# A change to a kernel

A Trainium2 kernel in Tile. Each change is traced through the code before it is run; then its result is given, and at the end why.

## The inputs

The reference program's inputs, by name, type and shape:

~~~text
x: float32 [4, 512, 512]
ctx_1024: float32 [4, 512, 256]
L0_xattn_Wq: float32 [128, 256]
L0_xattn_bq: float32 [128]
L0_xattn_Wk: float32 [128, 256]
L0_xattn_bk: float32 [128]
L0_ffn_ln1_w: float32 [512]
L0_ffn_ln2_w: float32 [512]
L0_ffn_wq: float32 [512, 2048]
L0_ffn_wk: float32 [512, 2048]
L0_ffn_wv: float32 [512, 2048]
L0_ffn_wo: float32 [2048, 512]
L0_ffn_gate_w: float32 [16, 512]
L0_ffn_eg_w: float32 [16, 352, 512]
L0_ffn_eu_w: float32 [16, 352, 512]
L0_ffn_ed_w: float32 [16, 512, 352]
L0_ffn_sg_w: float32 [704, 512]
L0_ffn_su_w: float32 [704, 512]
L0_ffn_sd_w: float32 [512, 704]
~~~

## The kernel

This version passes the check below.

~~~python
import math
from contextlib import ExitStack
import concourse.bass as bass
import concourse.tile as tile
from concourse import mybir
from concourse.masks import make_identity
from concourse._compat import with_exitstack
F16 = mybir.dt.float16
F32 = mybir.dt.float32
I32 = mybir.dt.int32
U32 = mybir.dt.uint32
AF = mybir.ActivationFunctionType
ALU = mybir.AluOpType
AX = mybir.AxisListType
P = 128
B, S, D = 4, 512, 512
T = B * S
C = D // P
NT = S // P
CC = 256 // P
H, HD = 16, 128
G = 8
HG = H // G
GW = HG * HD
E, K, I = 16, 6, 352
SI = 704
G2 = 2 * I
IP = 3 * P
SR = SI - 5 * P
SCAP = 6
XN = 8
ON = 61
LB = T // P
NS = E * SCAP
XB = XN * P + 1
YX = XB + NS * P
WS = 256.0
HS = 16.0
VS = 64.0
PS = 4096.0
GS = 8.0
LAG = 1
MLAG = 2
PSC = 1.0 / (HS * WS)
@with_exitstack
def xattn_moe_block_kernel(ctx: ExitStack, tc: tile.TileContext, x, ctxT, wqkx, bqk, ln1, ln2,
                           wqk, wv, wo, gate, ew0, ew1, ed, sgu, sd, out, stop=None):
    nc = tc.nc
    const = ctx.enter_context(tc.tile_pool(name="const", bufs=1))
    hpool = ctx.enter_context(tc.tile_pool(name="hpool", bufs=4))
    dram = ctx.enter_context(tc.tile_pool(name="dram", bufs=1, space=bass.MemoryType.DRAM))
    psum = ctx.enter_context(tc.tile_pool(name="psum", bufs=1, space=bass.MemoryType.PSUM))
    NB = dict(a=2, s=4, w=2)
    def bank(tag, name):
        return psum.tile([P, 512], F32, tag=tag, name=name, bufs=NB[tag])
    def split(hi, lo, src, scale):
        nc.scalar.activation(hi, src, AF.Copy, scale=scale)
        nc.vector.scalar_tensor_tensor(lo, src, scale, hi, ALU.mult, ALU.subtract)
    def split1(hi, lo, src):
        nc.scalar.activation(hi, src, AF.Copy)
        nc.vector.tensor_tensor(lo, src, hi, ALU.subtract)
    def mm3(o, terms, start=True, stop=True):
        n = len(terms)
        for j, (lh, ll, rh, rl) in enumerate(terms):
            nc.tensor.matmul(o, lh, rh, start=start and j == 0, stop=False)
            nc.tensor.matmul(o, lh, rl, start=False, stop=False)
            nc.tensor.matmul(o, ll, rh, start=False, stop=stop and j == n - 1)
    def flip(o, i):
        return nc.sync.dma_start_transpose(out=o, in_=i)
    def after(ins, first):
        tc.add_manual_dep(ins.ins, first.ins.name,
                          mybir.DependencyInfo(mybir.DependencyClass.NoSync, mybir.DependencyReason.DATA),
                          reason="order on the queue")
    mhalf = const.tile([P, NT], F32, name="mhalf")
    nc.vector.memset(mhalf, -0.5)
    def rsqrt(o, v, eps):
        n = o.shape[1]
        nc.vector.tensor_scalar(o, v, eps, None, ALU.add)
        nc.gpsimd.tensor_tensor(o, o, mhalf[:, :n], ALU.pow)
    ident = const.tile([P, P], F32, name="ident")
    make_identity(nc, ident)
    big16 = const.tile([P, P], F16, name="big16")
    nc.vector.tensor_scalar(big16, ident, 32768.0, None, ALU.mult)
    tri = const.tile([P, P], F32, name="tri")
    neg16 = const.tile([P, P], F16, name="neg16")
    nc.gpsimd.memset(tri, 1.0)
    nc.gpsimd.affine_select(out=tri, in_=tri, pattern=[[1, P]], compare_op=ALU.is_gt, fill=0.0,
                            base=0, channel_multiplier=-1)
    nc.vector.tensor_scalar(neg16, tri, -60000.0, None, ALU.mult)
    su = const.tile([P, P], F16, name="su")
    nc.vector.tensor_copy(su, tri)
    onesm = const.tile([P, P], F16, name="onesm")
    nc.vector.memset(onesm, 1.0)
    ones16 = const.tile([1, S], F16, name="ones16")
    nc.vector.memset(ones16, 16.0)
    ln2b = const.tile([P, D], F32, name="ln2b")
    nc.sync.dma_start(ln2b, ln2.partition_broadcast(P))
    nc.vector.tensor_scalar(ln2b, ln2b, HS, None, ALU.mult)
    ioi = const.tile([P, E], I32, name="ioi")
    nc.gpsimd.iota(ioi, pattern=[[1, E]], base=0, channel_multiplier=0)
    ioe = const.tile([P, E], F32, name="ioe")
    nc.vector.tensor_copy(ioe, ioi)
    kp1 = const.tile([P, K], F32, name="kp1")
    nc.vector.tensor_scalar(kp1, ioe[:, :K], 1.0, None, ALU.add)
    ebase = const.tile([P, E], F32, name="ebase")
    nc.vector.tensor_scalar(ebase, ioe, float(T), None, ALU.mult)
    tokid = const.tile([P, B * NT], I32, name="tokid")
    nc.gpsimd.iota(tokid, pattern=[[P, B * NT]], base=0, channel_multiplier=1)
    iop = const.tile([P, 1], F32, name="iop")
    nc.vector.tensor_copy(iop, tokid[:, 0:1])
    hid_d = [dram.tile([P, NT, D], F32, name=f"hid_d{b}") for b in range(B)]
    x1_d = [dram.tile([P, NT, D], F32, name=f"x1_d{b}") for b in range(B)]
    wqk_d = [dram.tile([P, 2048], F16, name=f"wqk_d{h}") for h in range(H)]
    wv_d = [dram.tile([P, 8 * GW], F16, name=f"wv_d{g}") for g in range(G)]
    wo_d = [dram.tile([P, 2 * HG * D], F16, name=f"wo_d{g}") for g in range(G)]
    h2_d = dram.tile([T + 1, 2 * D], F16, name="h2_d")
    r_d = [dram.tile([P, NT, D], F32, name=f"r_d{b}") for b in range(B)]
    l_d = dram.tile([(E * LB + 1) * P, 1], I32, name="l_d")
    y_d = dram.tile([YX + (ON - XN) * P, D], F32, name="y_d")
    dumi = const.tile([P, E * LB + 1], I32, name="dumi")
    nc.vector.memset(dumi, T)
    nc.gpsimd.dma_start(l_d.rearrange("(p n) o -> p (n o)", p=P), dumi)
    zrow = const.tile([1, 2 * D], F16, name="zrow")
    nc.vector.memset(zrow, 0.0)
    nc.gpsimd.dma_start(h2_d[T:T + 1, :], zrow)
    nc.gpsimd.dma_start(y_d[XN * P:XB, :], zrow.bitcast(F32))
    g32 = const.tile([P, C * E], F32, name="g32")
    nc.sync.dma_start(g32, gate)
    gtp = const.tile([P, 2, C, E], F16, name="gtp")
    gtf = gtp.rearrange("p a c e -> p a (c e)")
    split(gtf[:, 0], gtf[:, 1], g32, WS)
    cw = const.tile([P, B * NT, K], F32, name="cw")
    tid = const.tile([P, B * NT, K], F32, name="tid")
    slot = const.tile([P, B * NT, K], F32, name="slot")
    slotu = const.tile([P, B * NT, K], U32, name="slotu")
    macc = const.tile([P, E], F16, name="macc0")
    nc.vector.memset(macc, 0.0)
    scat = []
    hT = [None] * B
    h2T = [None] * B
    rp = ctx.enter_context(tc.tile_pool(name="rp", bufs=1))
    bctx = ctx.enter_context(ExitStack())
    def bpool(name, bufs=2):
        return bctx.enter_context(tc.tile_pool(name=name, bufs=bufs, reuse_waits="tile"))
    actx = ctx.enter_context(ExitStack())
    ap_ = actx.enter_context(tc.tile_pool(name="ap", bufs=1, side="right", reuse_waits="tile"))
    at_ = actx.enter_context(tc.tile_pool(name="at", bufs=2, side="right", reuse_waits="tile"))
    asm = actx.enter_context(tc.tile_pool(name="asm", bufs=4, side="right", reuse_waits="tile"))
    stg = bpool("stg")
    wp = bpool("wp")
    wg = bpool("wg")
    hq = bpool("hq")
    vp = bpool("vp")
    he = bpool("he")
    ht = bpool("ht")
    bsm = bpool("bsm", 5)
    xp = bpool("xp")
    x2p = bpool("x2p", 1)
    ln1b = ap_.tile([P, D], F32, name="ln1b")
    nc.sync.dma_start(ln1b, ln1.partition_broadcast(P))
    nc.vector.tensor_scalar(ln1b, ln1b, HS, None, ALU.mult)
    wx32 = at_.tile([P, 2 * CC * P], F32, tag="f32", name="wx32")
    nc.sync.dma_start(wx32, wqkx.rearrange("p a c d -> p (a c d)"))
    wxp = ap_.tile([P, 2, 2 * CC * P], F16, name="wxp")
    split(wxp[:, 0], wxp[:, 1], wx32, WS)
    bx32 = at_.tile([1, 2 * P], F32, tag="f32", name="bx32")
    nc.sync.dma_start(bx32, bqk)
    bxp = ap_.tile([1, 2, 2 * P], F16, name="bxp")
    split(bxp[:, 0], bxp[:, 1], bx32, WS)
    def norm(src, scale, eps):
        st = asm.tile([P, 6], F32, name="st")
        nc.vector.bn_stats(st, src)
        mv = asm.tile([P, 2], F32, name="mv")
        nc.vector.bn_aggr(mv, st)
        rs = asm.tile([P, 1], F32, name="rs")
        rsqrt(rs, mv[:, 1:2], eps)
        if scale != 1.0:
            nc.vector.tensor_scalar(rs, rs, scale, None, ALU.mult)
        nb = asm.tile([P, 1], F32, name="nb")
        nc.vector.scalar_tensor_tensor(nb, mv[:, 0:1], -1.0, rs, ALU.mult, ALU.mult)
        return rs, nb
    def xattn(b):
        ct32 = ap_.tile([P, CC, S], F32, name="ct32")
        nc.sync.dma_start(ct32, ctxT[b])
        xt = ap_.tile([P, NT, D], F32, name="xt")
        nc.sync.dma_start(xt, x[b].rearrange("(t p) d -> p t d", p=P))
        ctp = ap_.tile([P, 2, CC, S], F16, name="ctp")
        split(ctp[:, 0], ctp[:, 1], ct32, HS)
        qk = []
        for a in range(2):
            ps = bank("a", f"xq{b}_{a}")
            w0 = [a * CC * P + c * P for c in range(CC)]
            mm3(ps, [(wxp[:, 0, w0[c]:w0[c] + P], wxp[:, 1, w0[c]:w0[c] + P],
                      ctp[:, 0, c, :], ctp[:, 1, c, :]) for c in range(CC)], stop=False)
            nc.tensor.matmul(ps, bxp[:, 0, a * P:(a + 1) * P], ones16, start=False, stop=False)
            nc.tensor.matmul(ps, bxp[:, 1, a * P:(a + 1) * P], ones16, start=False, stop=True)
            t = ap_.tile([P, 2, S], F16, name=f"xqk{a}")
            split(t[:, 0], t[:, 1], ps, PSC)
            qk.append(t)
        n = [0]
        def tmp(nm, dt):
            n[0] += 1
            f = dt is F32
            if b == 0 and n[0] // 2 % 2:
                return he.tile([P, S] if f else [P, NT, 2, P], dt, tag="pe3" if f else "pn3", name=nm)
            return at_.tile([P, S] if f else [P, NT, 2, P], dt, tag="f32" if f else "f16", name=nm)
        def pair(t):
            f = t.rearrange("p k a q -> p (k a q)")
            return f, f[:, :S], f[:, S:]
        yield
        lnp = ap_.tile([P, 2 * C, S], F16, name="lnp")
        ptp = ap_.tile([P, 2 * C, S], F16, name="ptp")
        for m in range(NT):
            ml = slice(m * P, (m + 1) * P)
            ps = bank("s", f"en{b}_{m}")
            mm3(ps, [(qk[0][:, 0, ml], qk[0][:, 1, ml], qk[1][:, 0], qk[1][:, 1])])
            nm = asm.tile([P, 1], F32, name="nm")
            nc.vector.tensor_reduce(nm, ps, AX.X, ALU.max, negate=True)
            pm = tmp("pm", F32)
            sm = asm.tile([P, 1], F32, name="sm")
            nc.scalar.activation(pm, ps, AF.Exp, bias=nm, accum_out=sm)
            rc = asm.tile([P, 1], F32, name="rc")
            nc.vector.reciprocal(rc, sm)
            nc.vector.tensor_scalar(rc, rc, PS, None, ALU.mult)
            pn, hi, lo = pair(tmp("pn", F16))
            split(hi, lo, pm, rc)
            flip(ptp[:, :, ml], pn)
            yield
            rs, nb = norm(xt[:, m, :], WS, 1e-5)
            lx = tmp("lx", F32)
            nc.gpsimd.tensor_scalar(lx, xt[:, m, :], rs, nb, ALU.mult, ALU.add)
            lh, hi, lo = pair(tmp("lh", F16))
            split1(hi, lo, lx)
            flip(lnp[:, :, ml], lh)
            yield
        hT[b] = hpool.tile([P, 2 * C, S], F16, tag="hT", name=f"hT{b}")
        for t in range(NT):
            ps = bank("w", f"xm{b}_{t}")
            tl = slice(t * P, (t + 1) * P)
            xv = xt[:, t, :]
            mm3(ps, [(lnp[:, c, tl], lnp[:, C + c, tl], ptp[:, c], ptp[:, C + c]) for c in range(C)])
            nc.vector.scalar_tensor_tensor(xv, ps, 1.0 / (WS * PS), xv, ALU.mult, ALU.add)
            nc.sync.dma_start(x1_d[b][:, t, :], xv)
            rs, nb = norm(xv, 1.0, 1e-5)
            yield
            hd = tmp("hd", F32)
            nc.gpsimd.tensor_scalar(hd, xv, rs, nb, ALU.mult, ALU.add)
            hh, hi, lo = pair(tmp("hh", F16))
            ms = asm.tile([P, 1], F32, name="ms")
            nc.scalar.activation(hi, hd, AF.Square, scale=1.0 / math.sqrt(D), accum_out=ms)
            nc.sync.dma_start(hid_d[b][:, t, :], hd)
            if stop == "A":
                nc.sync.dma_start(out[b, tl], hd)
            r3 = asm.tile([P, 1], F32, name="r3")
            rsqrt(r3, ms, 1e-6)
            yield
            hn = tmp("hn", F32)
            nc.vector.scalar_tensor_tensor(hn, hd, r3, ln1b, ALU.mult, ALU.mult)
            split1(hi, lo, hn)
            flip(hT[b][:, :, tl], hh)
            yield
    if stop == "A":
        for b in range(B):
            for _ in xattn(b):
                pass
        return
    for _ in xattn(0):
        pass
    shx = {}
    def shared_pool():
        actx.close()
        sp = ctx.enter_context(tc.tile_pool(name="sp", bufs=1, side="right", reuse_waits="tile"))
        shw = shx["w"] = sp.tile([P, 2, C * 2 * SI], F16, name="shw")
        sdw = shx["d"] = sp.tile([P, 2, 6 * D], F16, name="sdw")
        for j in range(0, C * 2 * SI, 1024):
            pieces.append((shw[:, :, j:min(j + 1024, C * 2 * SI)], sgu[:, j:min(j + 1024, C * 2 * SI)]))
        for j in range(0, 6 * D, 1024):
            pieces.append((sdw[:, :, j:j + 1024], sd[:, j:j + 1024]))
    def fetch(b, pool, tag, n, src, scr, nm):
        w = pool.tile([P, 2, n], F16, tag=tag, name=f"{nm}_{b}")
        if b > 0:
            nc.gpsimd.dma_start(w.rearrange("p a n -> p (a n)"), scr)
            return w
        st_ = stg.tile([P, 1024], F32, tag="st", name=f"{nm}_st")
        nc.sync.dma_start(st_[:, :n], src)
        split(w[:, 0], w[:, 1], st_[:, :n], WS)
        nc.gpsimd.dma_start(scr, w.rearrange("p a n -> p (a n)"))
        return w
    pieces = []
    def shared_weights():
        if pieces:
            dst, src = pieces.pop(0)
            st_ = stg.tile([P, 1024], F32, tag="st", name="shst")
            n = src.shape[1]
            nc.gpsimd.dma_start(st_[:, :n], src)
            split(dst[:, 0], dst[:, 1], st_[:, :n], WS)
    def scatter(n):
        while scat and n:
            tt, k = scat.pop(0)
            ins = nc.gpsimd.indirect_dma_start(
                out=l_d, out_offset=bass.IndirectOffsetOnAxis(ap=slotu[:, tt, k:k + 1], axis=0),
                in_=tokid[:, tt:tt + 1], in_offset=None)
            tc.declare_no_dep(ins.ins, group="scat", reason="the slots differ")
            tc.add_to_no_dep_group("scat", ins.ins)
            scats.append(ins)
            n -= 1
    scats = []
    zz = {}
    def route1(b, x2):
        ms = bsm.tile([P, NT], F32, name="rms")
        for t in range(NT):
            sq = xp.tile([P, D], F16, name="rsq", bufs=1)
            nc.scalar.activation(sq, x2[:, t, :], AF.Square, scale=1.0 / math.sqrt(D),
                                 accum_out=ms[:, t:t + 1])
        rr = bsm.tile([P, NT], F32, name="rrs")
        rsqrt(rr, ms, 1e-6)
        h2T[b] = hpool.tile([P, 2 * C, S], F16, tag="hT", name=f"h2T{b}")
        for t in range(NT):
            tt = b * NT + t
            tl = slice(t * P, (t + 1) * P)
            h2 = xp.tile([P, D], F32, name="h2", bufs=1)
            nc.vector.scalar_tensor_tensor(h2, x2[:, t, :], rr[:, t:t + 1], ln2b, ALU.mult, ALU.mult)
            h2p = xp.tile([P, 2 * D], F16, name="h2p")
            split1(h2p[:, :D], h2p[:, D:], h2)
            nc.sync.dma_start(h2_d[tt * P:(tt + 1) * P, :], h2p)
            zz["flip"] = flip(h2T[b][:, :, tl], h2p)
            x1t = xp.tile([P, D], F32, name="x1t", bufs=1)
            nc.sync.dma_start(x1t, x1_d[b][:, t, :])
            nc.gpsimd.tensor_tensor(x1t, x1t, x2[:, t, :], ALU.add)
            nc.sync.dma_start(r_d[b][:, t, :], x1t)
    def route2(b):
        lg = bank("w", f"lg{b}")
        for t in range(NT):
            tl = slice(t * P, (t + 1) * P)
            n = 0
            for c in range(C):
                for a in range(2):
                    for e in range(2):
                        nc.tensor.matmul(lg[:, t * E:(t + 1) * E], h2T[b][:, a * C + c, tl], gtp[:, e, c, :],
                                         start=n == 0, stop=n == 15)
                        n += 1
        bs = slice(b * NT, (b + 1) * NT)
        lgv = lg[:, :NT * E].rearrange("p (t e) -> p t e", e=E)
        mx = rp.tile([P, NT], F32, name="gmx", bufs=1)
        nc.vector.tensor_reduce(mx, lgv, AX.X, ALU.max)
        pr = rp.tile([P, NT, E], F32, name="gpr", bufs=1)
        nc.vector.tensor_tensor(pr, lgv, mx.unsqueeze(2).to_broadcast([P, NT, E]), ALU.subtract)
        nc.scalar.activation(pr, pr, AF.Exp, scale=PSC)
        sm = rp.tile([P, NT], F32, name="gsm", bufs=1)
        nc.vector.tensor_reduce(sm, pr, AX.X, ALU.add)
        rc = rp.tile([P, NT], F32, name="grc", bufs=1)
        nc.vector.reciprocal(rc, sm)
        nc.vector.tensor_tensor(pr, pr, rc.unsqueeze(2).to_broadcast([P, NT, E]), ALU.mult)
        v8 = rp.tile([P, NT, 8], F32, name="v8", bufs=1)
        i8 = rp.tile([P, NT, 8], U32, name="i8", bufs=1)
        for t in range(NT):
            nc.vector.max(v8[:, t, :], pr[:, t, :])
            nc.vector.max_index(i8[:, t, :], v8[:, t, :], pr[:, t, :])
        sv = rp.tile([P, NT], F32, name="gsv", bufs=1)
        nc.vector.tensor_reduce(sv, v8[:, :, :K], AX.X, ALU.add)
        rv = rp.tile([P, NT], F32, name="grv", bufs=1)
        nc.vector.reciprocal(rv, sv)
        ix = rp.tile([P, NT, K], F32, name="ix", bufs=1)
        nc.vector.tensor_copy(ix, i8[:, :, :K])
        oh = rp.tile([P, NT * K, E], F32, name="oh", bufs=1)
        nc.vector.tensor_tensor(
            oh, ix.rearrange("p t k -> p (t k)").unsqueeze(2).to_broadcast([P, NT * K, E]),
            ioe.unsqueeze(1).to_broadcast([P, NT * K, E]), ALU.is_equal)
        mf = rp.tile([P, NT, E], F32, name="mf", bufs=1)
        nc.vector.tensor_reduce(mf, oh.rearrange("p (t k) e -> p t e k", k=K), AX.X, ALU.add)
        mm = rp.tile([P, NT, E], F16, name="mm", bufs=1)
        nc.vector.tensor_copy(mm, mf)
        cs = mf
        for sft in (1, 2, 4, 8):
            nx = rp.tile([P, NT, E], F32, name="rcs", bufs=2)
            nc.vector.tensor_copy(nx[:, :, :sft], cs[:, :, :sft])
            nc.vector.tensor_tensor(nx[:, :, sft:], cs[:, :, sft:], cs[:, :, :E - sft], ALU.add)
            cs = nx
        nc.vector.tensor_tensor(cs, cs, mf, ALU.mult)
        nc.vector.tensor_tensor(pr, pr, rv.unsqueeze(2).to_broadcast([P, NT, E]), ALU.mult)
        zz[b] = oh, mm, cs, pr
    def route3(b):
        nonlocal macc
        oh, mm, cs, pr = zz[b]
        bs = slice(b * NT, (b + 1) * NT)
        rk = bank("w", f"rk{b}")
        for t in range(NT):
            o = rk[:, t * E:(t + 1) * E]
            nc.tensor.matmul(o, su, mm[:, t, :], start=True, stop=False)
            nc.tensor.matmul(o, onesm, macc, start=False, stop=True)
            m2 = const.tile([P, E], F16, name=f"macc{b}_{t}")
            nc.vector.tensor_tensor(m2, macc, mm[:, t, :], ALU.add)
            macc = m2
        rb = rp.tile([P, NT, E], F32, name="rb", bufs=1)
        nc.vector.tensor_tensor(rb, rk[:, :NT * E].rearrange("p (t e) -> p t e", e=E),
                                ebase.unsqueeze(1).to_broadcast([P, NT, E]), ALU.add)
        o4 = oh.rearrange("p (t k) e -> p t k e", k=K)
        w4 = rp.tile([P, NT * K, E], F32, name="w4", bufs=1)
        for t in range(NT):
            nc.vector.tensor_tensor(o4[:, t], cs[:, t, :].unsqueeze(1).to_broadcast([P, K, E]),
                                    kp1.unsqueeze(2).to_broadcast([P, K, E]), ALU.is_equal)
        for dst, val in ((slot, rb), (cw, pr)):
            for t in range(NT):
                nc.vector.tensor_tensor(w4[:, t * K:(t + 1) * K, :], o4[:, t],
                                        val[:, t, :].unsqueeze(1).to_broadcast([P, K, E]), ALU.mult)
            nc.vector.tensor_reduce(dst[:, bs, :].rearrange("p t k -> p (t k)"), w4, AX.X, ALU.add)
        nc.vector.tensor_tensor(w4, oh, ioe.unsqueeze(1).to_broadcast([P, NT * K, E]), ALU.mult)
        nc.vector.tensor_reduce(tid[:, bs, :].rearrange("p t k -> p (t k)"), w4, AX.X, ALU.add)
        nc.vector.tensor_copy(slotu[:, bs, :], slot[:, bs, :])
        for t in range(NT):
            for k in range(K):
                scat.append((b * NT + t, k))
    x2s, vts, aos, qks, pts = {}, {}, {}, {}, {}
    def values(b, g):
        hb = hT[b]
        wvt = fetch(b, wg, "wv", C * GW, wv[g], wv_d[g], f"wv{g}").rearrange("p a (c d) -> p a c d", c=C)
        vt = vts[b, g] = vp.tile([P, NT, 2, GW], F16, name="vt")
        for t in range(NT):
            tl = slice(t * P, (t + 1) * P)
            ps = bank("a", f"v{b}_{g}_{t}")[:, :GW]
            mm3(ps, [(hb[:, c, tl], hb[:, C + c, tl], wvt[:, 0, c], wvt[:, 1, c]) for c in range(C)])
            split(vt[:, t, 0], vt[:, t, 1], ps, VS * PSC)
    def queries(b, h):
        hb = hT[b]
        wt = fetch(b, wp, "wqk", 1024, wqk[h], wqk_d[h], f"wqk{h}").rearrange("p l (a c d) -> p l a c d", a=2, c=C)
        qk = qks[b, h] = []
        for a in range(2):
            ps = bank("a", f"qk{b}_{h}_{a}")
            mm3(ps, [(wt[:, 0, a, c], wt[:, 1, a, c], hb[:, c], hb[:, C + c]) for c in range(C)])
            t = hq.tile([P, 2, S], F16, tag=f"qk{a}", name=f"qkt{a}")
            split(t[:, 0], t[:, 1], ps, PSC * (4.0 / math.sqrt(HD) if a == 0 else 0.25))
            qk.append(t)
    def scores(b, h):
        qk = qks[b, h]
        pt = pts[b, h] = ht.tile([P, 2 * NT, S], F16, name="pt")
        for t in range(NT):
            w = (t + 1) * P
            tl = slice(t * P, w)
            ps = bank("s", f"sc{b}_{h}_{t}")
            nc.tensor.matmul(ps[:, :w], qk[0][:, 0, tl], qk[1][:, 0, :w], start=True, stop=False)
            nc.tensor.matmul(ps[:, :w], qk[0][:, 0, tl], qk[1][:, 1, :w], start=False, stop=False)
            nc.tensor.matmul(ps[:, :w], qk[0][:, 1, tl], qk[1][:, 0, :w], start=False, stop=False)
            nc.tensor.matmul(ps[:, tl], big16, neg16, start=False, stop=True)
            nm = bsm.tile([P, 1], F32, name="bnm")
            nc.vector.tensor_reduce(nm, ps[:, :w], AX.X, ALU.max, negate=True)
            pe = he.tile([P, w], F32, tag=f"pe{t}", name=f"pe{t}")
            sm = bsm.tile([P, 1], F32, name="bsum")
            nc.scalar.activation(pe, ps[:, :w], AF.Exp, bias=nm, accum_out=sm)
            rc = bsm.tile([P, 1], F32, name="brc")
            nc.vector.reciprocal(rc, sm)
            nc.vector.tensor_scalar(rc, rc, PS, None, ALU.mult)
            pn = he.tile([P, t + 1, 2, P], F16, tag=f"pn{t}", name=f"pn{t}")
            split(pn[:, :, 0], pn[:, :, 1], pe.rearrange("p (k q) -> p k q", q=P), rc)
            flip(pt[:, :2 * (t + 1), tl], pn.rearrange("p k a q -> p (k a q)"))
    def attend(b, h):
        g, hh = divmod(h, HG)
        vt, pt = vts[b, g], pts[b, h]
        if hh == 0:
            aos[b, g] = vp.tile([P, HG, 2, S], F16, name="ao")
        ao = aos[b, g]
        pv = bank("w", f"av{b}_{h}")
        hl = slice(hh * HD, (hh + 1) * HD)
        for k in range(NT):
            mm3(pv[:, k * P:], [(vt[:, k, 0, hl], vt[:, k, 1, hl], pt[:, 2 * k, k * P:],
                                 pt[:, 2 * k + 1, k * P:])], start=k == 0, stop=k == NT - 1)
        split(ao[:, hh, 0], ao[:, hh, 1], pv, 1.0 / PS)
    def project(b, g):
        if g == 0:
            x2s[b] = x2p.tile([P, NT, D], F32, name="x2")
            nc.gpsimd.dma_start(x2s[b], hid_d[b])
        ao, x2 = aos[b, g], x2s[b]
        wot = fetch(b, wg, "wo", HG * D, wo[g], wo_d[g], f"wo{g}").rearrange("p a (c d) -> p a c d", c=HG)
        for t in range(NT):
            tl = slice(t * P, (t + 1) * P)
            ps = bank("w", f"wo{b}_{g}_{t}")
            mm3(ps, [(ao[:, j, 0, tl], ao[:, j, 1, tl], wot[:, 0, j], wot[:, 1, j]) for j in range(HG)])
            nc.vector.scalar_tensor_tensor(x2[:, t, :], ps, 1.0 / (VS * WS), x2[:, t, :], ALU.mult, ALU.add)
    NH = B * H
    back = None
    for n in range(NH + LAG):
        if n < NH:
            b, h = divmod(n, H)
            if h == 0:
                back = xattn(b + 1) if b + 1 < B else None
                if b == B - 1:
                    shared_pool()
            queries(b, h)
            if h % HG == 0:
                values(b, h // HG)
        m = n - LAG
        if 0 <= m < NH:
            attend(*divmod(m, H))
        if n < NH:
            scores(*divmod(n, H))
        if 0 <= m < NH:
            b, h = divmod(m, H)
            if h % HG == HG - 1:
                project(b, h // HG)
            if h == H - 1:
                route1(b, x2s[b])
                if stop == "B":
                    nc.sync.dma_start(out[b].rearrange("(t p) d -> p t d", p=P), x2s[b])
        if m >= H:
            b, h = divmod(m - H, H)
            if h == 1:
                route2(b)
            elif h == 2:
                route3(b)
            scatter(2)
            shared_weights()
        if back is not None and n % H != H - 1:
            for _ in range(2):
                next(back, None)
        elif back is not None:
            for _ in back:
                pass
    if stop == "B":
        return
    bctx.close()
    st2 = ctx.enter_context(tc.tile_pool(name="st2", bufs=2, side="right", reuse_waits="tile"))
    accs = {}
    def residual(b):
        if b not in accs:
            pool = hpool if b else st2
            accs[b] = pool.tile([P, NT, D], F32, tag="hT", name=f"acc{b}", bufs=None if b else 1)
            nc.sync.dma_start(accs[b], r_d[b])
        return accs[b]
    shw, sdw = shx["w"], shx["d"]
    def shared(b, half):
        SH = S // 2
        cl = slice(half * SH, (half + 1) * SH)
        hs = st2.tile([P, 6, 2, SH], F16, name="hs")
        for ic in range(6):
            R = P if ic < 5 else SR
            def proj(ps, a):
                o0 = ic * 8 * P + a * C * P
                mm3(ps, [(shw[:, 0, o0 + c * P:o0 + (c + 1) * P], shw[:, 1, o0 + c * P:o0 + (c + 1) * P],
                          h2T[b][:, c, cl], h2T[b][:, C + c, cl]) for c in range(C)])
            sg = st2.tile([P, SH], F32, name="ssg")
            hf = st2.tile([P, SH], F32, name="shf")
            pg = bank("a", f"sg{b}_{half}_{ic}")[:, :SH]
            proj(pg, 0)
            nc.scalar.activation(sg[:R], pg[:R], AF.Silu, scale=PSC)
            if ic < 5:
                pu = bank("w", f"su{b}_{half}_{ic}")[:, :SH]
                proj(pu, 1)
                nc.vector.scalar_tensor_tensor(hf[:R], pu, GS * PSC, sg[:R], ALU.mult, ALU.mult)
            else:
                nc.vector.tensor_scalar(hf[:R], pg[R:2 * R], GS * PSC, None, ALU.mult)
                nc.vector.tensor_tensor(hf[:R], hf[:R], sg[:R], ALU.mult)
            split1(hs[:R, ic, 0], hs[:R, ic, 1], hf[:R])
        acc = residual(b)
        for t in range(half * NT // 2, (half + 1) * NT // 2):
            tl = slice(t * P - half * SH, (t + 1) * P - half * SH)
            ps = bank("s", f"sy{b}_{t}")
            mm3(ps, [(hs[:R_, ic, 0, tl], hs[:R_, ic, 1, tl],
                      sdw[:R_, 0, ic * D:(ic + 1) * D], sdw[:R_, 1, ic * D:(ic + 1) * D])
                     for ic in range(6) for R_ in ((P if ic < 5 else SR),)])
            nc.vector.scalar_tensor_tensor(acc[:, t], ps, 1.0 / (GS * WS), acc[:, t], ALU.mult, ALU.add)
    shared(0, 0)
    route2(B - 1)
    shared(0, 1)
    route3(B - 1)
    scatter(B * NT * K)
    for b in (1, 2):
        for half in range(2):
            shared(b, half)
    mw = ctx.enter_context(tc.tile_pool(name="mw", bufs=2, reuse_waits="tile"))
    mp = ctx.enter_context(tc.tile_pool(name="mp", bufs=2, reuse_waits="tile"))
    ms1 = ctx.enter_context(tc.tile_pool(name="ms1", bufs=1, reuse_waits="tile"))
    def part(dst, src):
        st_ = mw.tile([P, IP * 4], F32, tag="est", name="est", bufs=3)
        n = dst.shape[2]
        src(st_[:, :n])
        split(dst[:, 0], dst[:, 1], st_[:, :n], WS)
    NG = C * G2
    lrows = l_d.rearrange("(r n) o -> r (n o)", n=P)
    lt = ms1.tile([NS, P], I32, name="lt")
    for e in range(E):
        nc.sync.dma_start(lt[e * SCAP:(e + 1) * SCAP, :], lrows[e * LB:e * LB + SCAP, :])
    ids = ms1.tile([P, NS], U32, name="ids")
    def to_ids(dst, src, n, nm):
        f = ms1.tile([P, P], F32, name=nm)
        nc.vector.tensor_copy(f[:n], src)
        ps = bank("w", nm + "p")
        nc.tensor.transpose(ps[:, :n], f[:n], ident[:n, :n])
        nc.vector.tensor_copy(dst, ps[:, :n])
    to_ids(ids, lt, NS, "ltf")
    cps = bank("w", "cnt")
    nc.tensor.matmul(cps[:, :E], onesm, macc, start=True, stop=True)
    cnt = ms1.tile([P, E], F32, name="cnt")
    nc.vector.tensor_copy(cnt, cps[:, :E])
    NL = LB - SCAP
    thr = ms1.tile([P, NL], F32, name="thr")
    nc.vector.tensor_scalar(thr, ioe[:, SCAP:], float(P), None, ALU.mult)
    gt = ms1.tile([P, E, NL], F32, name="gt")
    nc.vector.tensor_tensor(gt, cnt.unsqueeze(2).to_broadcast([P, E, NL]),
                            thr.unsqueeze(1).to_broadcast([P, E, NL]), ALU.is_gt)
    mt = ms1.tile([P, E], F32, name="mt")
    nc.vector.tensor_reduce(mt, gt, AX.X, ALU.add)
    cs = mt
    for sft in (1, 2, 4, 8):
        nx = ms1.tile([P, E], F32, name=f"cs{sft}")
        nc.vector.tensor_copy(nx[:, :sft], cs[:, :sft])
        nc.vector.tensor_tensor(nx[:, sft:], cs[:, sft:], cs[:, :E - sft], ALU.add)
        cs = nx
    tot = ms1.tile([1, 1], I32, name="tot")
    nc.vector.tensor_copy(tot, cs[0:1, E - 1:E])
    fl = ms1.tile([P, E], F32, name="fl")
    nc.vector.tensor_scalar(fl, cs, iop, None, ALU.is_le)
    ex = ms1.tile([P, 1], F32, name="ex")
    nc.vector.tensor_reduce(ex, fl, AX.X, ALU.add)
    nc.vector.tensor_tensor(fl, fl, mt, ALU.mult)
    eb = ms1.tile([P, 1], F32, name="eb")
    nc.vector.tensor_reduce(eb, fl, AX.X, ALU.add)
    ri = ms1.tile([P, 1], F32, name="ri")
    nc.vector.scalar_tensor_tensor(ri, ex, float(LB), iop, ALU.mult, ALU.add)
    nc.vector.tensor_tensor(ri, ri, eb, ALU.subtract)
    nc.vector.tensor_scalar(ri, ri, float(SCAP), float(E * LB), ALU.add, ALU.min)
    riu = ms1.tile([P, 1], U32, name="riu")
    nc.vector.tensor_copy(riu, ri)
    lo_ = ms1.tile([P, P], I32, name="lo_")
    nc.gpsimd.indirect_dma_start(out=lo_, out_offset=None, in_=lrows,
                                 in_offset=bass.IndirectOffsetOnAxis(ap=riu, axis=0))
    oids = ms1.tile([P, P], U32, name="oids")
    to_ids(oids, lo_, P, "lof")
    nc.vector.tensor_scalar(ex, ex, float(E - 1), None, ALU.min)
    dg = ms1.tile([P, P], F16, name="dg")
    nc.vector.tensor_scalar(dg, ident, ex, None, ALU.mult)
    wps = bank("w", "wix")
    nc.tensor.matmul(wps[:, :P], onesm, dg, start=True, stop=True)
    wxf = ms1.tile([P, P], F32, name="wxf")
    nc.vector.tensor_scalar(wxf, wps[:, :P], float(P), iop, ALU.mult, ALU.add)
    wix = ms1.tile([P, P], U32, name="wix")
    nc.vector.tensor_copy(wix, wxf)
    adj = ms1.tile([P, E], F32, name="adj")
    nc.vector.tensor_tensor(adj, cs, mt, ALU.subtract)
    nc.vector.tensor_scalar(adj, adj, float(P), -float(SCAP * P), ALU.mult, ALU.add)
    yru = ms1.tile([P, B * NT, K], U32, name="yru")
    yrc = ms1.tile([P, B * NT, K], U32, name="yrc")
    for b in range(B):
        sha = [P, NT * K, E]
        sl = slice(b * NT, (b + 1) * NT)
        tf = tid[:, sl].rearrange("p t k -> p (t k)")
        oha = ms1.tile(sha, F32, name="oha")
        nc.vector.tensor_tensor(oha, tf.unsqueeze(2).to_broadcast(sha), ioe.unsqueeze(1).to_broadcast(sha),
                                ALU.is_equal)
        nc.vector.tensor_tensor(oha, oha, adj.unsqueeze(1).to_broadcast(sha), ALU.mult)
        bx = ms1.tile([P, NT * K], F32, name="bx")
        nc.vector.tensor_reduce(bx, oha, AX.X, ALU.add)
        rk = ms1.tile([P, NT * K], F32, name="rkk")
        nc.vector.scalar_tensor_tensor(rk, tf, -float(T), slot[:, sl].rearrange("p t k -> p (t k)"),
                                       ALU.mult, ALU.add)
        ge = ms1.tile([P, NT * K], F32, name="ge")
        nc.vector.tensor_scalar(ge, rk, float(SCAP * P), None, ALU.is_ge)
        nc.vector.tensor_tensor(bx, bx, rk, ALU.add)
        yr = ms1.tile([P, NT * K], F32, name="yr")
        nc.vector.scalar_tensor_tensor(yr, tf, float(SCAP * P), rk, ALU.mult, ALU.add)
        nc.vector.tensor_scalar(yr, yr, float(XB), None, ALU.add)
        dv = ms1.tile([P, NT * K], F32, name="dv")
        nc.vector.scalar_tensor_tensor(dv, bx, float(XN * P), yr, ALU.min, ALU.subtract)
        nc.vector.tensor_tensor(dv, dv, ge, ALU.mult)
        nc.vector.tensor_tensor(dv, dv, yr, ALU.add)
        nc.vector.tensor_copy(yrc[:, sl].rearrange("p t k -> p (t k)"), dv)
        nc.vector.scalar_tensor_tensor(ge, bx, float(XN * P), ge, ALU.is_ge, ALU.mult)
        nc.vector.tensor_scalar(bx, bx, float(YX - 2 * XN * P), None, ALU.add)
        nc.vector.tensor_tensor(bx, bx, ge, ALU.mult)
        nc.vector.tensor_scalar(bx, bx, float(XN * P), None, ALU.add)
        nc.vector.tensor_copy(yru[:, sl].rearrange("p t k -> p (t k)"), bx)
    hns = []
    for j in range(3):
        t = ms1.tile([P, 2, IP], F16, name=f"hn{j}")
        nc.vector.memset(t, 0.0)
        hns.append(t)
    RI = (P, P, I - 2 * P)
    pend = []
    count = [0]
    def item(wt, dt, idx, row):
        n = count[0]
        count[0] += 1
        xg = mp.tile([P, 2 * D], F16, name="xg", bufs=4)
        nc.gpsimd.indirect_dma_start(out=xg, out_offset=None, in_=h2_d,
                                     in_offset=bass.IndirectOffsetOnAxis(ap=idx, axis=0))
        xT = mp.tile([P, 2 * C, P], F16, name="xT", bufs=3)
        flip(xT, xg)
        pg = bank("a", f"g{n}")[:, :I]
        pu = bank("w", f"u{n}")[:, :I]
        for c in range(C):
            for o, o0 in ((pg, c * G2), (pu, c * G2 + I)):
                nc.tensor.matmul(o, xT[:, c], wt[:, 0, o0:o0 + I], start=c == 0, stop=False)
                nc.tensor.matmul(o, xT[:, c], wt[:, 1, o0:o0 + I], start=False, stop=False)
            for o, o0 in ((pg, c * G2), (pu, c * G2 + I)):
                nc.tensor.matmul(o, xT[:, C + c], wt[:, 0, o0:o0 + I], start=False, stop=c == C - 1)
        sg = mp.tile([P, I], F32, name="sg")
        nc.scalar.activation(sg, pg, AF.Silu, scale=PSC)
        hf = mp.tile([P, I], F32, name="hf")
        nc.vector.scalar_tensor_tensor(hf, pu, GS * PSC, sg, ALU.mult, ALU.mult)
        hn = hns[n % 3]
        split1(hn[:, 0, :I], hn[:, 1, :I], hf)
        hhT = mp.tile([P, 6, P], F16, name="hhT", bufs=3)
        flip(hhT, hn.rearrange("p a d -> p (a d)"))
        pend.append((n, hhT, dt, row))
        down(MLAG)
    def down(keep):
        while len(pend) > keep:
            n, hhT, dt, row = pend.pop(0)
            ps = bank("s", f"y{n}")
            mm3(ps, [(hhT[:R, ic], hhT[:R, 3 + ic], dt[:R, 0, ic * D:(ic + 1) * D], dt[:R, 1, ic * D:(ic + 1) * D])
                     for ic, R in enumerate(RI)])
            yt = mp.tile([P, D], F32, name="yt")
            nc.scalar.activation(yt, ps, AF.Copy, scale=1.0 / (GS * WS))
            nc.sync.dma_start(y_d[row:row + P, :], yt)
    def weights(load):
        wt = mw.tile([P, 2, NG], F16, name="wt")
        dt = mw.tile([P, 2, 3 * D], F16, name="dt")
        for j in range(2):
            part(wt[:, :, j * G2 * 2:(j + 1) * G2 * 2], lambda o, j=j: load(o, (ew0, ew1)[j]))
        part(dt, lambda o: load(o, ed))
        return wt, dt
    def static_weights(e):
        def load(dst, src):
            ins = nc.sync.dma_start(dst, src[e * P:(e + 1) * P, :])
            if e == 0:
                after(ins, zz["flip"])
        return weights(load)
    def extra_weights(o):
        def load(dst, src):
            nc.gpsimd.indirect_dma_start(out=dst, out_offset=None, in_=src,
                                         in_offset=bass.IndirectOffsetOnAxis(ap=wix[:, o:o + 1], axis=0))
        return weights(load)
    def extra(o, wd, row):
        item(*wd, oids[:, o:o + 1], row)
    def combine(k, idx, rows, tts=range(B * NT)):
        for tt in tts:
            acc = residual(tt // NT)[:, tt % NT]
            yg = mp.tile([P, D], F32, name="yg", bufs=3)
            nc.gpsimd.indirect_dma_start(out=yg, out_offset=None, in_=y_d[:rows, :],
                                         in_offset=bass.IndirectOffsetOnAxis(ap=idx[:, tt, k:k + 1], axis=0))
            nc.vector.scalar_tensor_tensor(acc, yg, cw[:, tt, k:k + 1], acc, ALU.mult, ALU.add)
            if k == K - 1:
                nc.sync.dma_start(out[tt // NT, (tt % NT) * P:(tt % NT + 1) * P, :], acc)
    work = []
    for e in range(E):
        work.append((e, None))
        if e * XN // (E - K) != (e + 1) * XN // (E - K) and e < E - K:
            work.append((None, e * XN // (E - K)))
    load = lambda e, o: static_weights(e) if o is None else extra_weights(o)
    nxt = load(*work[0])
    for i, (e, o) in enumerate(work):
        wd = nxt
        for j in range(SCAP if o is None else 1):
            if o is None:
                n = e * SCAP + j
                item(*wd, ids[:, n:n + 1], XB + n * P)
            else:
                extra(o, wd, o * P)
            if j == 0 and i + 1 < len(work):
                nxt = load(*work[i + 1])
            if o is None and e > E - K and j >= MLAG:
                combine(e - (E - K) - 1, yrc, XB + e * SCAP * P, range(4 * (j - MLAG), 4 * (j - MLAG) + 4))
    down(0)
    shared(3, 0)
    shared(3, 1)
    combine(K - 1, yrc, YX)
    if stop is None or stop == "all":
        rv = nc.values_load(tot[0:1, 0:1], min_val=0, max_val=E * NL)
        with tc.If(rv > XN):
            for o in range(XN, ON):
                extra(o, extra_weights(o), YX + (o - XN) * P)
            down(0)
            for k in range(K):
                combine(k, yru, YX + (ON - XN) * P)
def _pc(a, n):
    return a.reshape(n, 128, -1).transpose(1, 0, 2)
def host_layout(i):
    import numpy as np
    f = {k: np.asarray(v) for k, v in i.items()}
    g = lambda n: f["L0_ffn_" + n]
    r = {}
    r["x"] = f["x"]
    r["ctxT"] = f["ctx_1024"].transpose(0, 2, 1).reshape(B, CC, P, S).transpose(0, 2, 1, 3)
    r["wqkx"] = np.stack([_pc(f["L0_xattn_Wq"].T, CC), _pc(f["L0_xattn_Wk"].T, CC)], 1)
    r["bqk"] = np.concatenate([f["L0_xattn_bq"], f["L0_xattn_bk"]])[None, :]
    r["ln1"] = g("ln1_w")
    r["ln2"] = g("ln2_w")
    r["wqk"] = np.stack([g(n).reshape(C, P, H, HD).transpose(2, 1, 0, 3) for n in ("wq", "wk")], 2)
    r["wv"] = g("wv").reshape(C, P, G, GW).transpose(2, 1, 0, 3)
    r["wo"] = g("wo").reshape(G, HG, P, D).transpose(0, 2, 1, 3)
    for n in ("wqk", "wv", "wo"):
        r[n] = r[n].reshape(r[n].shape[0], P, -1)
    r["gate"] = _pc(g("gate_w").T, C).reshape(P, C * E)
    egu = np.concatenate([g("eg_w"), g("eu_w")], 1).transpose(0, 2, 1)
    r["ew0"], r["ew1"] = egu.reshape(E, 2, 2, P, G2).transpose(1, 0, 3, 2, 4).reshape(2, E * P, 2 * G2)
    ed = np.pad(g("ed_w").transpose(0, 2, 1), ((0, 0), (0, IP - I), (0, 0)))
    r["ed"] = ed.reshape(E, 3, P, D).transpose(0, 2, 1, 3).reshape(E * P, 3 * D)
    sg, su = (_pc(g(n).T, C) for n in ("sg_w", "su_w"))
    cols = [w[:, :, j * P:(j + 1) * P].reshape(P, C * P) for j in range(5) for w in (sg, su)]
    cols.append(np.concatenate([sg[:, :, 5 * P:], su[:, :, 5 * P:]], 2).reshape(P, C * P))
    r["sgu"] = np.concatenate(cols, 1)
    r["sd"] = _pc(np.pad(g("sd_w").T, ((0, 6 * P - SI), (0, 0))), 6).reshape(P, 6 * D)
    return {k: np.ascontiguousarray(v) for k, v in r.items()}
_OUTS = [((B, S, D), "float32")]
def kernel(**inputs):
    import numpy as _np
    import concourse.bacc as _bacc
    import concourse.tile as _tile
    from concourse import mybir as _mybir
    from concourse.bass_utils import run_bass_kernel_spmd as _run
    nc = _bacc.Bacc("TRN2", target_bir_lowering=False, num_devices=1)
    arrays, args = {}, []
    for name, a in host_layout(inputs).items():
        arrays[f"in_{name}_dram"] = a
        args.append(nc.dram_tensor(f"in_{name}_dram", a.shape, _mybir.dt.from_np(a.dtype), kind="ExternalInput").ap())
    for i, (shape, dtype) in enumerate(_OUTS):
        dt = _mybir.dt.from_np(_np.dtype(dtype))
        args.append(nc.dram_tensor(f"out_{i}_dram", shape, dt, kind="ExternalOutput").ap())
    with _tile.TileContext(nc, schedule_with_timeline_sim=True) as tc:
        xattn_moe_block_kernel(tc, *args)
    r = _run(nc, [arrays], core_ids=[0])
    return r.results[0]["out_0_dram"]
~~~

## The check

Each version is built for the chip and then run in the instruction-level simulator with its race detector on. The run must end, and the outputs must be finite and agree with the reference within bounds. A version can fail by a data race, a semaphore race, a deadlock, NaN or inf, wrong values, a read of memory that it has not written, or a refusal by the build. The simulator fills memory that was never written with NaN and refuses most reads of bytes that still belong to an earlier tile. Tile gives a tile its slot at its first write; tiles of one tag take their slots in the order in which the code first writes them, while other ready work may be reordered; a deadlock over slots is found when the kernel is built. The race detector takes semaphore waits and drains, with what follows from them, as order. Queue order serves between TensorE's matmuls and transposes, except in the row-tile case below; on another engine it does not order a compute instruction's write after an earlier compute instruction's read, whatever the distance. It also counts as data races, when nothing orders them, two engines on one PSUM bank and 32-partition quadrant, reads included; two matmuls from different row tiles of one tiling mode into one bank and quadrant; and two Pool instructions in which different Q7 cores both read or both write the same 16 partitions, the cores being counted from each operand's start partition. A wait on an engine's compute instruction covers its earlier compute instructions. Most reads of SBUF or PSUM bytes last written under another tensor's name are refused, padding included.

## Change 1, to the kernel above

~~~diff
--- before.py
+++ after.py
@@ -159,11 +159,11 @@
     ln1b = ap_.tile([P, D], F32, name="ln1b")
     nc.sync.dma_start(ln1b, ln1.partition_broadcast(P))
     nc.vector.tensor_scalar(ln1b, ln1b, HS, None, ALU.mult)
-    wx32 = at_.tile([P, 2 * CC * P], F32, tag="f32", name="wx32")
+    wx32 = at_.tile([P, 2 * CC * P], F32, tag="f", name="wx32")
     nc.sync.dma_start(wx32, wqkx.rearrange("p a c d -> p (a c d)"))
     wxp = ap_.tile([P, 2, 2 * CC * P], F16, name="wxp")
     split(wxp[:, 0], wxp[:, 1], wx32, WS)
-    bx32 = at_.tile([1, 2 * P], F32, tag="f32", name="bx32")
+    bx32 = at_.tile([1, 2 * P], F32, tag="f", name="bx32")
     nc.sync.dma_start(bx32, bqk)
     bxp = ap_.tile([1, 2, 2 * P], F16, name="bxp")
     split(bxp[:, 0], bxp[:, 1], bx32, WS)
@@ -180,9 +180,9 @@
         nc.vector.scalar_tensor_tensor(nb, mv[:, 0:1], -1.0, rs, ALU.mult, ALU.mult)
         return rs, nb
     def xattn(b):
-        ct32 = ap_.tile([P, CC, S], F32, name="ct32")
+        ct32 = stg.tile([P, 1024], F32, tag="st", name="ct32").rearrange("p (c s) -> p c s", c=CC)
         nc.sync.dma_start(ct32, ctxT[b])
-        xt = ap_.tile([P, NT, D], F32, name="xt")
+        xt = (ap_ if b else x2p).tile([P, NT, D], F32, tag="xt" if b else "x2", name=f"xt{b}")
         nc.sync.dma_start(xt, x[b].rearrange("(t p) d -> p t d", p=P))
         ctp = ap_.tile([P, 2, CC, S], F16, name="ctp")
         split(ctp[:, 0], ctp[:, 1], ct32, HS)
@@ -194,22 +194,25 @@
                       ctp[:, 0, c, :], ctp[:, 1, c, :]) for c in range(CC)], stop=False)
             nc.tensor.matmul(ps, bxp[:, 0, a * P:(a + 1) * P], ones16, start=False, stop=False)
             nc.tensor.matmul(ps, bxp[:, 1, a * P:(a + 1) * P], ones16, start=False, stop=True)
-            t = ap_.tile([P, 2, S], F16, name=f"xqk{a}")
+            t = ap_.tile([P, 2, S], F16, name=f"xqk{a}", bufs=2)
             split(t[:, 0], t[:, 1], ps, PSC)
             qk.append(t)
-        n = [0]
+        n = dict(f=0, h=0)
         def tmp(nm, dt):
-            n[0] += 1
-            f = dt is F32
-            if b == 0 and n[0] // 2 % 2:
-                return he.tile([P, S] if f else [P, NT, 2, P], dt, tag="pe3" if f else "pn3", name=nm)
-            return at_.tile([P, S] if f else [P, NT, 2, P], dt, tag="f32" if f else "f16", name=nm)
+            k = "f" if dt is F32 else "h"
+            n[k] += 1
+            if b == 0:
+                pool, tag = ((he, "pe3"), (xp, "h2" if n[k] % 4 else "x1t"))[n[k] % 2 == 0] if k == "f" else \
+                    ((he, "pn3"), (xp, "h2p"))[n[k] % 2]
+            else:
+                pool, tag = at_, k
+            return pool.tile([P, S] if k == "f" else [P, 2 * S], dt, tag=tag, name=nm,
+                             bufs=1 if tag in ("h2", "x1t") else None)
         def pair(t):
-            f = t.rearrange("p k a q -> p (k a q)")
-            return f, f[:, :S], f[:, S:]
+            return t, t[:, :S], t[:, S:]
         yield
-        lnp = ap_.tile([P, 2 * C, S], F16, name="lnp")
-        ptp = ap_.tile([P, 2 * C, S], F16, name="ptp")
+        lnp, ptp = ((ap_ if b else ht).tile([P, 2 * C, S], F16, tag=nm if b else "pt", name=f"{nm}{b}")
+                    for nm in ("lnp", "ptp"))
         for m in range(NT):
             ml = slice(m * P, (m + 1) * P)
             ps = bank("s", f"en{b}_{m}")
@@ -264,8 +267,12 @@
             for _ in xattn(b):
                 pass
         return
-    for _ in xattn(0):
-        pass
+    bg = [xattn(b) for b in range(B)]
+    def step(b, n=1):
+        for _ in range(n):
+            next(bg[b], None)
+    step(0, 99)
+    step(1, 1 + 2 * NT)
     shx = {}
     def shared_pool():
         actx.close()
@@ -318,13 +325,13 @@
         for t in range(NT):
             tt = b * NT + t
             tl = slice(t * P, (t + 1) * P)
-            h2 = xp.tile([P, D], F32, name="h2", bufs=1)
+            h2 = xp.tile([P, D], F32, tag="h2", name="h2", bufs=1)
             nc.vector.scalar_tensor_tensor(h2, x2[:, t, :], rr[:, t:t + 1], ln2b, ALU.mult, ALU.mult)
-            h2p = xp.tile([P, 2 * D], F16, name="h2p")
+            h2p = xp.tile([P, 2 * D], F16, tag="h2p", name="h2p")
             split1(h2p[:, :D], h2p[:, D:], h2)
             nc.sync.dma_start(h2_d[tt * P:(tt + 1) * P, :], h2p)
             zz["flip"] = flip(h2T[b][:, :, tl], h2p)
-            x1t = xp.tile([P, D], F32, name="x1t", bufs=1)
+            x1t = xp.tile([P, D], F32, tag="x1t", name="x1t", bufs=1)
             nc.sync.dma_start(x1t, x1_d[b][:, t, :])
             nc.gpsimd.tensor_tensor(x1t, x1t, x2[:, t, :], ALU.add)
             nc.sync.dma_start(r_d[b][:, t, :], x1t)
@@ -432,7 +439,7 @@
             qk.append(t)
     def scores(b, h):
         qk = qks[b, h]
-        pt = pts[b, h] = ht.tile([P, 2 * NT, S], F16, name="pt")
+        pt = pts[b, h] = ht.tile([P, 2 * NT, S], F16, tag="pt", name="pt")
         for t in range(NT):
             w = (t + 1) * P
             tl = slice(t * P, w)
@@ -449,9 +456,10 @@
             rc = bsm.tile([P, 1], F32, name="brc")
             nc.vector.reciprocal(rc, sm)
             nc.vector.tensor_scalar(rc, rc, PS, None, ALU.mult)
-            pn = he.tile([P, t + 1, 2, P], F16, tag=f"pn{t}", name=f"pn{t}")
-            split(pn[:, :, 0], pn[:, :, 1], pe.rearrange("p (k q) -> p k q", q=P), rc)
-            flip(pt[:, :2 * (t + 1), tl], pn.rearrange("p k a q -> p (k a q)"))
+            pn = he.tile([P, 2 * w], F16, tag=f"pn{t}", name=f"pn{t}")
+            pv = pn.rearrange("p (k a q) -> p k a q", a=2, q=P)
+            split(pv[:, :, 0], pv[:, :, 1], pe.rearrange("p (k q) -> p k q", q=P), rc)
+            flip(pt[:, :2 * (t + 1), tl], pn)
     def attend(b, h):
         g, hh = divmod(h, HG)
         vt, pt = vts[b, g], pts[b, h]
@@ -466,7 +474,7 @@
         split(ao[:, hh, 0], ao[:, hh, 1], pv, 1.0 / PS)
     def project(b, g):
         if g == 0:
-            x2s[b] = x2p.tile([P, NT, D], F32, name="x2")
+            x2s[b] = x2p.tile([P, NT, D], F32, tag="x2", name="x2")
             nc.gpsimd.dma_start(x2s[b], hid_d[b])
         ao, x2 = aos[b, g], x2s[b]
         wot = fetch(b, wg, "wo", HG * D, wo[g], wo_d[g], f"wo{g}").rearrange("p a (c d) -> p a c d", c=HG)
@@ -476,12 +484,12 @@
             mm3(ps, [(ao[:, j, 0, tl], ao[:, j, 1, tl], wot[:, 0, j], wot[:, 1, j]) for j in range(HG)])
             nc.vector.scalar_tensor_tensor(x2[:, t, :], ps, 1.0 / (VS * WS), x2[:, t, :], ALU.mult, ALU.add)
     NH = B * H
-    back = None
     for n in range(NH + LAG):
         if n < NH:
             b, h = divmod(n, H)
             if h == 0:
-                back = xattn(b + 1) if b + 1 < B else None
+                for j in range(1, b + 1):
+                    step(j, 99)
                 if b == B - 1:
                     shared_pool()
             queries(b, h)
@@ -508,12 +516,9 @@
                 route3(b)
             scatter(2)
             shared_weights()
-        if back is not None and n % H != H - 1:
-            for _ in range(2):
-                next(back, None)
-        elif back is not None:
-            for _ in back:
-                pass
+        if n < NH:
+            b, h = divmod(n, H)
+            step(min(b + 1, B - 1), 2 if h < 10 else 1)
     if stop == "B":
         return
     bctx.close()
~~~

### Trace

Step 1. The hunks, in order.
- `wx32`, `bx32`: tag `f32` becomes `f` in `at_`.
- `ct32` moves from `ap_` to `stg` tag `st` and is viewed as [P, 2, 512]. `xt` goes to `x2p` tag `x2` for b=0 and to `ap_` tag `xt` otherwise.
- `xqk{a}` gets bufs=2. `tmp` counts F32 and F16 separately and, for b=0, draws from `he` (`pe3`, `pn3`) and `xp` (`h2`, `x1t`, `h2p`). `pair` works on a flat [P, 1024] tile. `lnp`/`ptp` for b=0 come from `ht` tag `pt`.
- The run order of the xattn generators changes: `bg`, `step(0, 99)`, `step(1, 1 + 2 * NT)`.
- `h2`, `h2p`, `x1t`, `pt` and `x2` get explicit tags. `pn` becomes flat [P, 2w].
- The main loop loses `back` and gains `step(j, 99)` at h=0 and `step(min(b + 1, B - 1), 2 if h < 10 else 1)`.

Step 2. Does the new schedule finish each generator before its results are read? The yields are one after the qk section, 2 x 4 in the score loop and 3 x 4 in the last loop, so 21, and the 22nd `next` ends it. `step(0, 99)` exhausts xattn(0), so `hT[0]` exists before `queries(0, 0)`. `step(1, 9)` stops xattn(1) at its ninth yield, after the `lnp` flip of m=3. At n=0 the first step creates `hT[1]`; two per trip give the remaining 13 calls by n=6. At n=16, h=0, `step(1, 99)` does nothing. Over b=1, bg[2] receives 2*10 + 6 = 26 calls against 22 needed, and the same holds for bg[3] over b=2. At n=48 bg[1..3] are all spent before `shared_pool()` runs `actx.close()`, so no tile of `ap_`, `at_` or `asm` is written afterwards. Later calls on bg[3] return None. n=64 is excluded by `if n < NH`.

Step 3. Can two generators be open together and contend for the single-buffer `ap_` tags? bg[1] is the only one started before the loop besides the finished bg[0]. bg[2] first steps at the end of n=16, after bg[1] is spent, and bg[3] at the end of n=32. `ctp`, `xt`, `lnp` and `ptp` therefore see one owner at a time in code order, and each predecessor's last reader stands earlier in the code.

Step 4. Tag `x2`, bufs=1. xt0 is written first, and its last reads are `hd` and the `x1_d` store at t=3 of xattn(0). The next tile of the tag is x2s[0], written by `nc.gpsimd.dma_start(x2s[b], hid_d[b])` in `project(0, 0)` at m=1, n=2. All xt0 accessors precede it in code, so the slot is released without help from x2s[0]. Shapes are both [P, 4, 512] F32. For b>0, x2s order is as before: x2s[0] ends in `route1(0)` at n=16 and x2s[1] starts at n=18.

Step 5. Tag `pt`, bufs=2. For b=0, `ptp` is written first (flip in m=0) and `lnp` second; they take both slots and both live until the last `mm3` of xattn(0). `scores(0, 0)` wants a third slot, and everything that releases the first is earlier code that needs no `pt`. Is the generator unpacking sound? It yields exactly two tiles, `nm` is local to the generator expression, and both are [P, 8, 512] F16, like `pt`. All of each is written: four flips of 8 blocks by 128 columns.
For `pt` in scores, block 2k is read from column k*P on, and `flip(pt[:, :2 * (t + 1), tl], pn)` writes blocks below 2(t+1) for column t, so every t>=k is covered.

Step 6. `tmp` for b=0. F32 counts: pm1 `pe3`, lx2 `h2`, pm3 `pe3`, lx4 `x1t`, and so on; in the last loop hd9 `pe3`, hn10 `h2`, hd11 `pe3`, hn12 `x1t`, last hn16 `x1t`. F16 counts: pn1 index 1 `h2p`, lh2 `pn3`, alternating; hh9 `h2p`, hh10 `pn3`. Does an instruction sequence hold a slot while waiting for one only a later step frees? At t=0, hd sits in `pe3`, hh in `h2p`, hn in `h2`; hn's previous tenant is lx6, whose reader `split1` is done earlier. No circle forms. Sizes: `h2` and `x1t` are [P, 512] F32 in `route1`, `h2p` is [P, 1024] F16, `pe3` is [P, 512] F32, and `pn3` is [P, 2*512] F16; all equal. bufs is 1 for `h2` and `x1t` at both sites, and the pool's 2 elsewhere. The conditional expression parses as one choice on `k == "f"`, so no tuple slips.

Step 7. wx32 and bx32 are read by `split` before any tmp of xattn(1). hd, hh and hn of one t hold two `f` and one `h`; the next hd needs the slot of the former hd or of the former hn, whichever is free first, and the readers of both stand earlier.

Step 8. `ct32` in `st`, bufs=2, 4096 bytes. `ctxT[b]` is [P, 2, 512] and the view is [P, 2, 512], wholly written before `split` reads it. `fetch` and `shared_weights` take the same tag, each freed by its own split. For xattn(2) at n=16 the load waits only for earlier splits.

Step 9. Flat `pn`: 2w = (t+1)*256, so `(k a q)` with a=2, q=128 gives k=t+1. `pv[:, :, 0]` is [P, t+1, 128] and agrees with the `pe` view. Byte order equals the former tile's. The name `pv` in `scores` does not touch the one in `attend`. All DMA transposes remain on the sync queue through `flip`, so the Trainium skill's warning in its DMA page, about two transposing streams in flight at once, meets only one stream.

Step 10. `xqk0`/`xqk1` with bufs=2: four tiles of 2048 bytes, 4096 more than before. The removed `ct32` in `ap_` was 2*512*4 = 4096 bytes. The right side is unchanged, and no new tag or larger tile appears on the left, so space does not grow.

Step 11. `hT` order: hT0, hT1, then h2T0 at n=16 from `route1(0)`, which precedes the step call of that trip, then hT2. This is the former order, since hT2 appears at bg[2]'s tenth call, n=20. For b=3, h2T3 still follows hT3.

Step 12. PSUM: every `bank` tile of a generator is consumed before the next yield; in xattn, `ps` of `xm` is read by the update before `yield`. No bank is held over other work, and engine crossings on a bank are tracked by tile dependencies.

Step 13. Weighing. No trace reached a fault. The riskiest access is xt0 in the single `x2` slot followed by x2s[0]; it closes because `step(0, 99)` places all xt0 readers before `project(0, 0)`. The `pt` sharing closes likewise. The forecast is that the version passes, with some remainder for a slot or order effect in the builder not visible in print.

Verdict before the run: it passes the check (chance of passing: 89 in 100).

### Result

The version passed the check.

## Why change 1 passed

A near version read memory that it had not written, or went out of bounds:

~~~text
RuntimeError: Attempt to read data for sbuf tensor hT0_413 (id: 91) accessed memory that's partially uninitialized
~~~

From that version to this one:

~~~diff
--- before.py
+++ after.py
@@ -272,10 +272,6 @@
         for _ in range(n):
             next(bg[b], None)
-    step(0)
-    step(1)
-    step(0, 2 * NT)
-    for _ in range(2 * NT):
-        step(0)
-        step(1)
+    step(0, 99)
+    step(1, 1 + 2 * NT)
     shx = {}
     def shared_pool():
@@ -523,5 +519,5 @@
         if n < NH:
             b, h = divmod(n, H)
-            step(min(b + 1, B - 1), 2 if b == 0 else 1 + (h < 2))
+            step(min(b + 1, B - 1), 2 if h < 10 else 1)
     if stop == "B":
         return
~~~

The easiest break is an unfinished generator: `hT[0]` is filled only by `flip(hT[b][:, :, tl], hh)`, one token tile per `t`, in the last section of `xattn(0)`. The main loop never advances that generator, since `step(min(b + 1, B - 1), ...)` starts at 1 and `for j in range(1, b + 1)` skips 0. `step(0, 99)` is thus the line that keeps it right: 21 yields need 22 calls to finish.

The near version gave `bg[0]` 1 + 8 + 8 = 17 calls. Yields 1 to 9 end the score part, 10 to 12 belong to t=0, 13 to 15 to t=1, and the 17th is the second yield of t=2. The flips of t=2 and t=3 were never emitted, so half the columns of `hT0` stayed unwritten when `queries(0, 0)` read all of `hb[:, c]`. The message names `hT0_413` as partially uninitialized, which fits exactly.

The rule comes from the check and the message: most reads of unwritten SBUF are refused, among them the matmuls' reads of `hT0` here. `bg[1]` had 9 calls before the main loop in both versions. The changed loop pacing is not at fault, because `step(j, 99)` drains generators 1 to 3 before their queries.

The trace in hindsight. The forecast was right. Step 2 decided it: its 21 yields, 22 calls, 13 remaining by n=6 and 26 calls per later batch all recount correctly, and it closes the `hT[0]` risk that the near version fell into. Step 13 ranks the `x2` slot as riskiest; the near run points at the generator count instead, though `step(0, 99)` is the closing line named for both. The pass settles the doubts on the shared `pt`, `x2`, `h2`, `x1t` and `h2p` slots for build and simulator. A chip run is not run.

To carry over. When a change re-paces Python generators that emit kernel code, count yields against calls for each one and confirm that it is exhausted before the first read of the tile it fills, above all where the main loop never advances it.
